# Layer-0 output-projection bias: split into three bf16 rows earlier, in a buffer of its own, with its loads and semaphores regrouped

A Trainium2 kernel in raw Bass, reviewed for correctness before it was run.

## The reference

~~~python
import numpy as np
import jax
import jax.numpy as jnp
def _softmax(x, axis=-1):
    return jax.nn.softmax(x, axis=axis)
def _gelu(x):
    return jax.nn.gelu(x, approximate=True)
def _silu(x):
    return jax.nn.silu(x)
def _sigmoid(x):
    return jax.nn.sigmoid(x)
def _layernorm(x, axis=-1, eps=1e-05):
    m = jnp.mean(x, axis=axis, keepdims=True)
    v = jnp.var(x, axis=axis, keepdims=True)
    return (x - m) / jnp.sqrt(v + eps)
def _scatter_add(tgt, idx, src, axis=0):
    return tgt.at[idx].add(src)
def _segment_sum(src, seg, n):
    return jax.ops.segment_sum(src, seg, n)
kernel_name = 'mk_sandwich_d2_jaxref_r8_42716a'
def setup_inputs(seed: int=0):
    np.random.seed(seed)
    _w = jnp.asarray
    def _L0_attn_setup():
        import jax, jax.numpy as jnp
        import numpy as np
        D_MODEL = 256
        N_HEADS = 16
        HEAD_DIM = D_MODEL // N_HEADS
        B, T = (2, 256)
        key = jax.random.key(seed)
        ks = jax.random.split(key, 9)
        s = 0.02
        x = jax.random.normal(ks[0], (B, T, D_MODEL), dtype=jnp.float32)
        Wq = jax.random.normal(ks[1], (N_HEADS, D_MODEL, HEAD_DIM), dtype=jnp.float32) * s
        bq = jax.random.normal(ks[2], (N_HEADS, HEAD_DIM), dtype=jnp.float32) * s
        Wk = jax.random.normal(ks[3], (N_HEADS, D_MODEL, HEAD_DIM), dtype=jnp.float32) * s
        bk = jax.random.normal(ks[4], (N_HEADS, HEAD_DIM), dtype=jnp.float32) * s
        Wv = jax.random.normal(ks[5], (N_HEADS, D_MODEL, HEAD_DIM), dtype=jnp.float32) * s
        bv = jax.random.normal(ks[6], (N_HEADS, HEAD_DIM), dtype=jnp.float32) * s
        Wo = jax.random.normal(ks[7], (D_MODEL, D_MODEL), dtype=jnp.float32) * s
        bo = jax.random.normal(ks[8], (D_MODEL,), dtype=jnp.float32) * s
        return {'x': x, 'Wq': Wq, 'bq': bq, 'Wk': Wk, 'bk': bk, 'Wv': Wv, 'bv': bv, 'Wo': Wo, 'bo': bo}
    _L0_attn_in = _L0_attn_setup()
    def _L0_ffn_setup():
        import jax, jax.numpy as jnp
        import numpy as np
        B, S, H = (1, 64, 256)
        I = 192
        E = 32
        K = 4
        SCALE = 1.8
        key = jax.random.key(seed)
        ks = jax.random.split(key, 9)
        init = lambda k, shape: jax.random.normal(k, shape, jnp.float32) * (1.0 / np.sqrt(shape[-1]))
        return {'x': jax.random.normal(ks[0], (B, S, H), jnp.float32), 'router_w': init(ks[1], (E, H)), 'router_b': jnp.zeros((E,), jnp.float32), 'gate_w': init(ks[2], (E, I, H)), 'up_w': init(ks[3], (E, I, H)), 'down_w': init(ks[4], (E, H, I)), 'shared_gate_w': init(ks[5], (I, H)), 'shared_up_w': init(ks[6], (I, H)), 'shared_down_w': init(ks[7], (H, I))}
    _L0_ffn_in = _L0_ffn_setup()
    def _L1_attn_setup():
        import jax, jax.numpy as jnp
        import numpy as np
        D_MODEL = 256
        NUM_HEADS = 16
        D_K = D_MODEL // NUM_HEADS
        SEQ = 256
        BATCH = 2
        THETA = 10000.0
        def _rope_tables(seq_len, d_k, theta, dtype):
            pos = jnp.arange(seq_len, dtype=dtype)[:, None]
            inv = theta ** (-(jnp.arange(0, d_k, 2, dtype=dtype) / d_k))
            ang = pos * inv
            sin = jnp.repeat(jnp.sin(ang), 2, axis=1)
            cos = jnp.repeat(jnp.cos(ang), 2, axis=1)
            return (sin, cos)
        def _apply_rope(x, sin, cos):
            xp = x.reshape(x.shape[:-1] + (x.shape[-1] // 2, 2))
            swapped = jnp.stack((-xp[..., 1], xp[..., 0]), axis=-1).reshape(x.shape)
            return x * cos + swapped * sin
        key = jax.random.key(seed)
        ks = jax.random.split(key, 5)
        s = 1.0 / np.sqrt(D_MODEL)
        return {'x': jax.random.normal(ks[0], (BATCH, SEQ, D_MODEL), jnp.float32), 'wq': jax.random.normal(ks[1], (D_MODEL, D_MODEL), jnp.float32) * s, 'wk': jax.random.normal(ks[2], (D_MODEL, D_MODEL), jnp.float32) * s, 'wv': jax.random.normal(ks[3], (D_MODEL, D_MODEL), jnp.float32) * s, 'wo': jax.random.normal(ks[4], (D_MODEL, D_MODEL), jnp.float32) * s}
    _L1_attn_in = _L1_attn_setup()
    def _L1_ffn_setup():
        import jax, jax.numpy as jnp
        import numpy as np
        B, S, H = (2, 256, 256)
        E, K, F = (32, 4, 176)
        FS = 704
        EPS = 1e-06
        CAP = 128
        key = jax.random.key(seed)
        ks = jax.random.split(key, 10)
        s = 0.02
        return {'hidden_states': jax.random.normal(ks[0], (B, S, H), jnp.float32), 'w_norm': 1.0 + 0.02 * jax.random.normal(ks[1], (H,), jnp.float32), 'w_router': s * jax.random.normal(ks[2], (H, E), jnp.float32), 'w_gate': s * jax.random.normal(ks[3], (E, H, F), jnp.float32), 'w_up': s * jax.random.normal(ks[4], (E, H, F), jnp.float32), 'w_down': s * jax.random.normal(ks[5], (E, F, H), jnp.float32), 'sw_gate': s * jax.random.normal(ks[6], (H, FS), jnp.float32), 'sw_up': s * jax.random.normal(ks[7], (H, FS), jnp.float32), 'sw_down': s * jax.random.normal(ks[8], (FS, H), jnp.float32), 'w_shared_gate': s * jax.random.normal(ks[9], (H, 1), jnp.float32)}
    _L1_ffn_in = _L1_ffn_setup()
    _d = {'L0_attn_x': _L0_attn_in['x'], 'L0_attn_Wq': _L0_attn_in['Wq'], 'L0_attn_bq': _L0_attn_in['bq'], 'L0_attn_Wk': _L0_attn_in['Wk'], 'L0_attn_bk': _L0_attn_in['bk'], 'L0_attn_Wv': _L0_attn_in['Wv'], 'L0_attn_bv': _L0_attn_in['bv'], 'L0_attn_Wo': _L0_attn_in['Wo'], 'L0_attn_bo': _L0_attn_in['bo'], 'L0_ffn_router_w': _L0_ffn_in['router_w'], 'L0_ffn_router_b': _L0_ffn_in['router_b'], 'L0_ffn_gate_w': _L0_ffn_in['gate_w'], 'L0_ffn_up_w': _L0_ffn_in['up_w'], 'L0_ffn_down_w': _L0_ffn_in['down_w'], 'L0_ffn_shared_gate_w': _L0_ffn_in['shared_gate_w'], 'L0_ffn_shared_up_w': _L0_ffn_in['shared_up_w'], 'L0_ffn_shared_down_w': _L0_ffn_in['shared_down_w'], 'L1_attn_wq': _L1_attn_in['wq'], 'L1_attn_wk': _L1_attn_in['wk'], 'L1_attn_wv': _L1_attn_in['wv'], 'L1_attn_wo': _L1_attn_in['wo'], 'L1_ffn_w_norm': _L1_ffn_in['w_norm'], 'L1_ffn_w_router': _L1_ffn_in['w_router'], 'L1_ffn_w_gate': _L1_ffn_in['w_gate'], 'L1_ffn_w_up': _L1_ffn_in['w_up'], 'L1_ffn_w_down': _L1_ffn_in['w_down'], 'L1_ffn_sw_gate': _L1_ffn_in['sw_gate'], 'L1_ffn_sw_up': _L1_ffn_in['sw_up'], 'L1_ffn_sw_down': _L1_ffn_in['sw_down'], 'L1_ffn_w_shared_gate': _L1_ffn_in['w_shared_gate']}
    _x0 = _d['L0_attn_x']
    _d['L0_attn_x'] = jax.random.normal(jax.random.fold_in(jax.random.key(seed), 1), (1, 1024, 256), dtype=_x0.dtype)
    del _x0
    return _d
def reference(L0_attn_x, L0_attn_Wq, L0_attn_bq, L0_attn_Wk, L0_attn_bk, L0_attn_Wv, L0_attn_bv, L0_attn_Wo, L0_attn_bo, L0_ffn_router_w, L0_ffn_router_b, L0_ffn_gate_w, L0_ffn_up_w, L0_ffn_down_w, L0_ffn_shared_gate_w, L0_ffn_shared_up_w, L0_ffn_shared_down_w, L1_attn_wq, L1_attn_wk, L1_attn_wv, L1_attn_wo, L1_ffn_w_norm, L1_ffn_w_router, L1_ffn_w_gate, L1_ffn_w_up, L1_ffn_w_down, L1_ffn_sw_gate, L1_ffn_sw_up, L1_ffn_sw_down, L1_ffn_w_shared_gate):
    def _L0_attn_ref(x, Wq, bq, Wk, bk, Wv, bv, Wo, bo):
        import jax, jax.numpy as jnp
        import numpy as np
        D_MODEL = 256
        N_HEADS = 16
        HEAD_DIM = D_MODEL // N_HEADS
        B, T = (2, 256)
        Bn, Tn, C = x.shape
        H, _, D = Wq.shape
        scale = D ** (-0.5)
        q = jnp.einsum('btc,hcd->bhtd', x, Wq) + bq[None, :, None, :]
        k = jnp.einsum('btc,hcd->bhtd', x, Wk) + bk[None, :, None, :]
        v = jnp.einsum('btc,hcd->bhtd', x, Wv) + bv[None, :, None, :]
        scores = jnp.einsum('bhtd,bhsd->bhts', q, k) * scale
        neg = jnp.finfo(scores.dtype).min
        causal = jnp.triu(jnp.full((Tn, Tn), neg, dtype=scores.dtype), k=1)
        probs = jax.nn.softmax(scores + causal, axis=-1)
        y = jnp.einsum('bhts,bhsd->bhtd', probs, v)
        y = y.transpose(0, 2, 1, 3).reshape(Bn, Tn, H * D)
        return y @ Wo + bo
    def _L0_ffn_ref(x, router_w, router_b, gate_w, up_w, down_w, shared_gate_w, shared_up_w, shared_down_w):
        import jax, jax.numpy as jnp
        import numpy as np
        B, S, H = (1, 64, 256)
        I = 192
        E = 32
        K = 4
        SCALE = 1.8
        b, s, h = x.shape
        xf = x.reshape(-1, h).astype(jnp.float32)
        logits = xf @ router_w.T + router_b
        top_vals, top_idx = jax.lax.top_k(logits, K)
        rw = jax.nn.softmax(top_vals, axis=-1) * SCALE
        combine = jnp.einsum('tke,tk->te', jax.nn.one_hot(top_idx, E, dtype=xf.dtype), rw)
        g = jax.nn.silu(jnp.einsum('th,eih->tei', xf, gate_w))
        u = jnp.einsum('th,eih->tei', xf, up_w)
        routed = jnp.einsum('tei,ehi,te->th', g * u, down_w, combine)
        sg = jax.nn.silu(xf @ shared_gate_w.T)
        su = xf @ shared_up_w.T
        shared = sg * su @ shared_down_w.T
        return (routed + shared).reshape(b, s, h)
    def _L1_attn_ref(x, wq, wk, wv, wo):
        import jax, jax.numpy as jnp
        import numpy as np
        D_MODEL = 256
        NUM_HEADS = 16
        D_K = D_MODEL // NUM_HEADS
        SEQ = 256
        BATCH = 2
        THETA = 10000.0
        def _rope_tables(seq_len, d_k, theta, dtype):
            pos = jnp.arange(seq_len, dtype=dtype)[:, None]
            inv = theta ** (-(jnp.arange(0, d_k, 2, dtype=dtype) / d_k))
            ang = pos * inv
            sin = jnp.repeat(jnp.sin(ang), 2, axis=1)
            cos = jnp.repeat(jnp.cos(ang), 2, axis=1)
            return (sin, cos)
        def _apply_rope(x, sin, cos):
            xp = x.reshape(x.shape[:-1] + (x.shape[-1] // 2, 2))
            swapped = jnp.stack((-xp[..., 1], xp[..., 0]), axis=-1).reshape(x.shape)
            return x * cos + swapped * sin
        B, S, D = x.shape
        H, dk = (NUM_HEADS, D_K)
        q = jnp.einsum('bsd,hkd->bhsk', x, wq.reshape(H, dk, D))
        k = jnp.einsum('bsd,hkd->bhsk', x, wk.reshape(H, dk, D))
        v = jnp.einsum('bsd,hkd->bhsk', x, wv.reshape(H, dk, D))
        sin, cos = _rope_tables(S, dk, THETA, x.dtype)
        q = _apply_rope(q, sin, cos)
        k = _apply_rope(k, sin, cos)
        scores = jnp.einsum('bhqk,bhsk->bhqs', q, k) / jnp.sqrt(jnp.asarray(dk, x.dtype))
        causal = jnp.triu(jnp.ones((S, S), dtype=bool), k=1)
        scores = jnp.where(causal, -jnp.inf, scores)
        attn = jax.nn.softmax(scores, axis=-1)
        out = jnp.einsum('bhqs,bhsv->bqhv', attn, v).reshape(B, S, H * dk)
        return jnp.einsum('bsf,df->bsd', out, wo)
    def _L1_ffn_ref(hidden_states, w_norm, w_router, w_gate, w_up, w_down, sw_gate, sw_up, sw_down, w_shared_gate):
        import jax, jax.numpy as jnp
        import numpy as np
        B, S, H = (2, 256, 256)
        E, K, F = (32, 4, 176)
        FS = 704
        EPS = 1e-06
        CAP = 128
        inp = hidden_states
        xf = inp.astype(jnp.float32)
        var = jnp.mean(xf * xf, axis=-1, keepdims=True)
        x = (w_norm * (xf * jax.lax.rsqrt(var + EPS))).astype(inp.dtype)
        Bq, Sq, Hq = x.shape
        x = x.reshape(-1, Hq)
        T = Bq * Sq
        logits = x @ w_router
        probs = jax.nn.softmax(logits.astype(jnp.float32), axis=-1)
        w_topk, sel = jax.lax.top_k(probs, K)
        w_topk = w_topk.astype(x.dtype)
        flat_e = sel.reshape(-1)
        order = jnp.argsort(flat_e)
        sorted_e = flat_e[order]
        counts = jnp.zeros((E,), jnp.int32).at[flat_e].add(1)
        starts = jnp.cumsum(counts) - counts
        pos = jnp.arange(T * K) - starts[sorted_e]
        tok = order // K
        valid = pos < CAP
        dest = jnp.where(valid, pos, CAP)
        buf = jnp.zeros((E, CAP + 1, Hq), x.dtype).at[sorted_e, dest].set(x[tok])
        buf = buf[:, :CAP]
        g = jnp.einsum('ech,ehf->ecf', buf, w_gate)
        u = jnp.einsum('ech,ehf->ecf', buf, w_up)
        y = jnp.einsum('ecf,efh->ech', jax.nn.silu(g) * u, w_down)
        wv = w_topk.reshape(-1)[order] * valid.astype(x.dtype)
        gath = y[sorted_e, jnp.minimum(pos, CAP - 1)]
        out = jnp.zeros((T, Hq), x.dtype).at[tok].add(gath * wv[:, None])
        sh = jax.nn.silu(x @ sw_gate) * (x @ sw_up) @ sw_down
        sh = jax.nn.sigmoid(x @ w_shared_gate) * sh
        out = out + sh
        return inp + out.reshape(Bq, Sq, Hq)
    x = L0_attn_x
    x = x + _layernorm(_L0_attn_ref(_layernorm(x, axis=-1), L0_attn_Wq, L0_attn_bq, L0_attn_Wk, L0_attn_bk, L0_attn_Wv, L0_attn_bv, L0_attn_Wo, L0_attn_bo), axis=-1)
    x = x + _layernorm(_L0_ffn_ref(_layernorm(x, axis=-1), L0_ffn_router_w, L0_ffn_router_b, L0_ffn_gate_w, L0_ffn_up_w, L0_ffn_down_w, L0_ffn_shared_gate_w, L0_ffn_shared_up_w, L0_ffn_shared_down_w), axis=-1)
    x = x + _layernorm(_L1_attn_ref(_layernorm(x, axis=-1), L1_attn_wq, L1_attn_wk, L1_attn_wv, L1_attn_wo), axis=-1)
    x = x + _layernorm(_L1_ffn_ref(_layernorm(x, axis=-1), L1_ffn_w_norm, L1_ffn_w_router, L1_ffn_w_gate, L1_ffn_w_up, L1_ffn_w_down, L1_ffn_sw_gate, L1_ffn_sw_up, L1_ffn_sw_down, L1_ffn_w_shared_gate), axis=-1)
    return x
_drawn_inputs = setup_inputs
def setup_inputs(seed=0):
    import zlib
    import numpy as np
    out = dict(_drawn_inputs(seed))
    spreads = {'L0_ffn_router_b': (0.0, 0.1)}
    factors = {'L0_attn_bq': 5.406,
     'L0_attn_bk': 8.0,
     'L1_ffn_w_norm': 8.0,
     'L1_ffn_w_router': 8.0,
     'L1_ffn_w_gate': 8.0,
     'L1_ffn_w_up': 8.0,
     'L1_ffn_w_down': 8.0,
     'L1_ffn_sw_gate': 8.0,
     'L1_ffn_sw_up': 8.0,
     'L1_ffn_sw_down': 8.0,
     'L1_ffn_w_shared_gate': 8.0}
    for name, (base, spread) in spreads.items():
        noise = np.random.default_rng([zlib.crc32(name.encode()), seed]).standard_normal(out[name].shape)
        drawn = base * np.exp(spread * noise) if base else spread * noise
        out[name] = jnp.asarray(drawn.astype(out[name].dtype))
    for name, factor in factors.items():
        out[name] = (out[name] * factor).astype(out[name].dtype)
    return out
~~~

## The kernel before

This version passed the check below.

Parts that the change does not touch are left out, as marked.

~~~python
import numpy as np
import concourse.bass as bass
from concourse import mybir
from contextlib import ExitStack
F32 = mybir.dt.float32
BF16 = mybir.dt.bfloat16
I32 = mybir.dt.int32
U32 = mybir.dt.uint32
ALU = mybir.AluOpType
ACT = mybir.ActivationFunctionType
AX = mybir.AxisListType
P = 128
T = 1024
NT = T // P
D = 256
KD = D // P
H = 16
DH = D // H
HG = 4
NG = H // HG
CH = 512
NC = T // CH
TPC = CH // P
E = 32
K = 4
SCALE = DH ** -0.5
LN_EPS = 1e-5
RMS_EPS = 1e-6
BIG = 1.0e30
SKIP = float(1 << 20)
CAP = 128
PARTS = 3
Q_PARTS = (0, 0, 0, 1, 1, 1, 2)
K_PARTS = (0, 1, 2, 0, 1, 2, 0)
COPY_ORDER = (((0, 0), (0, 1), (1, 0), (0, 2), (1, 1), (1, 2)), ((0, 0), (1, 0), (0, 1), (1, 1), (0, 2), (1, 2)))
LIST_AFTER = 10
HM = H // KD
NPROD = 7
KQ = NPROD * DH
NSH = 2
KX = KQ + NSH
GP = HG * DH
INTER = (192, 176)
SHARED = (192, 704)
HALF = P // 2
FULL = 1
SFULL = tuple(w // P for w in SHARED)
UPC = 2 * FULL + 1
EW = KD * UPC * P + D
SHARED_AT = (0, NC * (SFULL[0] + 1))
TILES = (64, 32)
NROWT = K * T // P
NTILE = (NROWT + E - 1, E)
E0 = (0, NTILE[0])
NR = (E, E + 1)
RING = 4
ROW_RING = 8
OUT_TILES = ((0, 3), (3, 5), (5, 7), (7, 8))
OUT_RING = 4
LAG = RING - 1
ROWS_EARLY = ROW_RING + 2 * LAG - 1
W_FIRST = 4
SPARE = 16
QUARTERS = 4
QT = NT // QUARTERS
QR = 32
QW = P // QR
ON_PE = ((2, 3, 6, 7), (6, 7))
# ... lines 69 to 76 left out
GATES_AT = D
W = D + K
RANKS, LISTS = 0, 1
PHASES = ((0, 0), (0, 1), (1, 0), (1, 1), (2, 0), (3, 0), (2, 1), (3, 1))
NPH = len(PHASES)
HEAD_START = 2
# ... lines 83 to 86 left out
STEPS = [(n, g, c, b) for n, (g, c) in enumerate(PHASES) for b in steps_of(c)]
NSTEP = len(STEPS)
PHASE_AT = [next(st for st, x in enumerate(STEPS) if x[0] == n) for n in range(NPH)] + [NSTEP]
TURN_STEP = 3
# ... lines 91 to 99 left out
MAX_UNITS = max_units()
NMAX = len(MAX_UNITS)
CHUNK_UNITS = [sum(u[1] < TPC * (c + 1) for u in MAX_UNITS) for c in range(NC)]
def part_chunk(u):
    return int(u >= CHUNK_UNITS[0])
RB = 3
PB = 3
OWN_AHEAD = 6
LATE_K = {4: (6, 0), 7: (6, 1), 10: (7, 0), 13: (7, 1)}
DEALT = ((((0, 1),), 0, 4), (((1, 0),), 3, 4), (((1, 1),), 4, 13), (((2, 0), (3, 0), (2, 1)), 13, 29), (((3, 1),), 29, 37))
ROWS_BEHIND = ((0, 1),)
ROWS_AT = {(1, 0): 5, (1, 1): 13, (2, 0): 18, (3, 0): 21, (2, 1): 29, (3, 1): 37}
ROWS_BY_ACT = 2
FRONT_AT = {(6, 4): (("yT", 0, 0), ("yT", 0, 1)), (6, 6): (("proj", 0, 0),), (6, 7): (("proj", 0, 1),),
# ... lines 114 to 140 left out
SCHEDULE = schedule()
REAR = (("turn", NPH - 1, 0), ("yT", 1, 0), ("yT", 1, 1), ("proj", 1, 0), ("proj", 1, 1), ("fT", 1, 0), ("fT", 1, 1),
        ("logits", 1, 0))
UNITS = [x for x in SCHEDULE if x[0] not in ("score", "weigh")] + list(REAR)
UNIT_NO = {x: n for n, x in enumerate(UNITS)}
# ... lines 146 to 149 left out
EMPTIED = [(emptier(x), sum(emptier(z) == emptier(x) for z in UNITS[:n + 1])) for n, x in enumerate(UNITS)]
DIAGONAL = [b >= TPC * c for _, _, c, b in STEPS]
def masked_steps(st):
    return sum(DIAGONAL[:st + 1])
NORMS = (("attention0a", TPC), ("attention0b", TPC), ("experts0b", 2), ("attention1", TPC), ("experts1b", TPC), ("sum1", NT))
NORMED = {name: sum(t for _, t in NORMS[:n]) for n, (name, _) in enumerate(NORMS)}
DVE_NORMS = (("experts0a", TPC), ("experts0b", 2), ("attention1", TPC))
DVE_NORMED = {name: sum(t for _, t in DVE_NORMS[:n]) for n, (name, _) in enumerate(DVE_NORMS)}
SCALES = ("attention0a", "attention0b", "experts0b", "attention1", "experts1b", "sum1")
SCALED = {name: n + 1 for n, name in enumerate(SCALES)}
DVE_PARTS = ((0, 0), (0, 1))
POOL_PARTS = ((1, 0), (1, 1))
TURNS = ("a0", "a1")
# ... lines 163 to 166 left out
UP_ORDER = (tuple(range(NC * (SFULL[0] + 1))), (0, 1, 2, 3, 5, 4) + tuple(range(6, NC * (SFULL[1] + 1))))
UP_POS = tuple({u: q for q, u in enumerate(o)} for o in UP_ORDER)
# ... lines 169 to 186 left out
def build(nc, a, out):
    ctx = ExitStack()
    with ctx:
        sems = {}
        def S(name):
            if name not in sems:
                sems[name] = ctx.enter_context(nc.semaphore(name))
# ... lines 194 to 201 left out
        def take_part(eng, L, m, j, part):
            eng.wait_ge(S(f"parts_p{part}_{L}"), 2 * m + j + 1)
            q = qkf(m, j)
            eng.tensor_tensor(q if part == 1 else by_rows(part_of(m, j, 2)), q, by_rows(part_of(m, j, part - 1)),
                              ALU.subtract)\
               .then_inc(left(L, m, j, part)[0], 1)
        def sb(name, shape, dt=F32):
            return ctx.enter_context(nc.sbuf_tensor(name, shape, dt))
        token_rows = [nc.dram_tensor(f"token_rows{L}", (T, D), F32).ap() for L in range(2)]
        outs = [nc.dram_tensor(f"outs{L}", (K * T + SPARE * TILES[0], D), F32).ap() for L in range(2)]
        xres = sb("xres", [P, NT, D])
        xn = sb("xn", [P, NT, W])
        xT = sb("xT", [P, KD, T])
        hb = sb("hb", [P, NT, D])
        identf = sb("identf", [P, P])
        identb = sb("identb", [P, P], BF16)
        mask_q = sb("mask_q", [P, P], BF16)
        before = sb("before", [P, P], BF16)
        ones = sb("ones", [P, P], BF16)
        stats = sb("stats", [P, NT, 6])
        mv = sb("mv", [P, NT, 2])
# ... lines 223 to 231 left out
        bias_qkv = sb("bias_qkv", [P, 3, KD])
        bias_o2 = sb("bias_o2", [1, 2, D])
        cos_t = sb("cos_t", [P, T])
        sin_t = sb("sin_t", [P, T])
        V = sb("V", [P, NT, H, 32])
        w_sgu = sb("w_sgu", [P, KD, 2 * SHARED[1]])
        w_sdn = sb("w_sdn", [P, SFULL[1] + 1, D])
        w_rt = sb("w_rt", [P, KD, E + 1])
        b_rt = sb("b_rt", [P, E])
        w_nm = sb("w_nm", [P, D])
        QA = sb("QA", [P, H, T], BF16)
        KA = sb("KA", [P, H, T], BF16)
        X = sb("X", [P, 10240])
        bias_parts = X[0:3 * 32, 7168:7168 + D].bitcast(BF16)
        bias_left = X[0:1, 7424:7424 + 2 * D]
        bias_mid = X[0:1, 7936:7936 + D].bitcast(BF16)
        def by_rows(t):
            return t.rearrange("p (c n) -> p c n", n=D)
        qk_first = w_sgu[:, :, :].rearrange("p k n -> p (k n)")[:, 0:2 * T].rearrange("p (j c n) -> p j c n", j=2, n=D)
        parts_first = X[:, 7168:10240].bitcast(BF16).rearrange("p (j r t) -> p j r t", j=2, r=PARTS)
        parts_k = sb("parts_k", [P, PARTS, T], BF16)
        parts_q = w_sdn[:, :, :].rearrange("p c n -> p (c n)").bitcast(BF16).rearrange("p (r t) -> p r t", r=PARTS)
        def qkf(m, j):
            return xn[:, TPC * j:TPC * (j + 1), 0:D] if m else qk_first[:, j, :, :]
        def part_of(m, j, part):
            return (parts_first[:, j, part, :], (parts_q, parts_k)[j][:, part, :])[m]
        probs = X[:, 0:PB * 2048].rearrange("p (n h t) -> p n h t", n=PB, h=HG)
        pv_sb = X[:, PB * 2048:PB * 2048 + 1024].rearrange("p (n t) -> p n t", n=2)
        y = hb
        swapped = X[:, 0:2 * T].rearrange("p (a t) -> p a t", a=2)
        by_cos = X[:, 2 * T:4 * T].rearrange("p (a t) -> p a t", a=2)
        swapped_late = hb[:, :, :].rearrange("p (j c) n -> p j (c n)", j=2)
        cos_late = X[:, PB * 2048:PB * 2048 + T]
        rden = sb("rden", [P, 2, TPC, HG])
# ... lines 266 to 268 left out
        QAf = QA[:, :, :].rearrange("p h t -> p (h t)").bitcast(F32)
        acts = (hb[:, :, :].rearrange("p t n -> p (t n)"), QAf)
        KAf = KA[:, :, :].rearrange("p h t -> p (h t)").bitcast(F32)
        erows = X[:, 0:OUT_RING * D].rearrange("p (r n) -> p r n", r=OUT_RING)
# ... lines 273 to 285 left out
        sums = [[t.rearrange("p (t n) -> p t n", t=NT) for t in (Vall[:, 2048:4096], X[:, 8192:10240], Vall[:, 0:2048], last)]
                for last in (hb[:, :, :].rearrange("p t n -> p (t n)"), X[:, 6144:8192])]
        onehot = X[:, 8192:9216].rearrange("p (t k e) -> p t k e", t=NT, k=K)
        prod = X[:, 9216:10240].rearrange("p (t k e) -> p t k e", t=NT, k=K)
# ... lines 290 to 353 left out
        ps = ctx.enter_context(nc.psum_tensor("ps", [P, 8, CH], F32))
        block = ctx.enter_context(nc.Block())
        @block.sync
        def _(sp):
# ... lines 358 to 364 left out
            def output_weights(L):
                sp.dma_start(w_o[:, :, :], a[f"wo{L}"].rearrange("(k p) n -> p k n", p=P)).then_inc(S("w_o"), 16)
            def row_of(dst, name, sem):
                n = dst.shape[1]
                sp.dma_start(dst[:, :], a[name].rearrange("(o n) -> o n", o=1).broadcast_to([P, n])).then_inc(sem, 16)
            def expert_constants(L):
                n, f = (2 * SFULL[L] + 1) * P, SFULL[L]
                sp.dma_start(w_rt[:, :, 0:NR[L]], a[f"router{L}"].rearrange("(k p) n -> p k n", p=P))\
                  .then_inc(S("w_router"), 16)
                sp.dma_start(w_sgu[:, :, 0:n], a[f"sgu{L}"]).then_inc(S("w_shared"), 16)
                sp.dma_start(w_sdn[:, 0:f, :], a[f"sdn{L}"][0:f * P, :].rearrange("(c p) n -> p c n", p=P))\
                  .then_inc(S("w_shared"), 16)
                sp.dma_start(w_sdn[0:SHARED[L] - f * P, f, :], a[f"sdn{L}"][f * P:SHARED[L], :])\
                  .then_inc(S("w_shared"), 16)
            def zero_outs():
                for k in range(K):
                    sp.dma_start(outs[1][k * T:(k + 1) * T, :].rearrange("(t p) d -> p t d", p=P),
                                 empty[:, 0:D].rearrange("p (o d) -> p o d", o=1).broadcast_to([P, NT, D]))\
                      .then_inc(S("outs_zero"), 16)
            attention_weights(0)
            sp.dma_start(bias_qkv[:, :, :], a["bqkv"]).then_inc(S("bias_qkv"), 16)
            for L in range(2):
                if L == 1:
                    sp.wait_ge(S("unit0"), UNIT_NO["proj", 1, 1] + 1)
                    attention_weights(1)
                    sp.wait_ge(S("e_down"), NTILE[0])
                if L == 0:
                    sp.wait_ge(S("consts"), 1)
                for x in range(NSH):
                    sp.dma_start(KA[KQ + x:KQ + x + 1, :, :], ones[:, :]).then_inc(S("k_ones"), 16)
                for m in range(KD):
                    for e in range(2):
                        g = 2 * m + e
                        for j, part in COPY_ORDER[m]:
# ... lines 399 to 401 left out
                            else:
                                sp.wait_ge(*left(L, m, j, 2))
                            for r in range(NPROD):
                                if those[r] == part:
                                    sp.dma_start(dst[r:KQ:NPROD, HG * g:HG * (g + 1), :],
                                                 part_of(m, j, part)[GP * e:GP * (e + 1), :])\
                                      .then_inc(S(f"qa_rows{L}_{g}"), 16)
                for n, (g, c) in enumerate(PHASES):
                    if n < ROWS_BY_ACT:
                        continue
                    sp.wait_ge(S(f"maxT{L}"), n + 1)
                    max_rows(sp, L, g, c)
                    if (g, c) == (1, 0):
                        output_weights(L)
                        if L == 0:
                            sp.dma_start(bias_o2[:, :, :], a["bo"].rearrange("(o a n) -> o a n", o=1, a=1)
                                         .broadcast_to([1, 2, D])).then_inc(S("bias_o"), 16)
                            row_of(b_rt, "router_b", S("bias_o"))
                            row_of(w_nm, "w_norm", S("bias_o"))
                            sp.dma_start(cos_t[:, :], a["cos"]).then_inc(S("rope"), 16)
                            sp.dma_start(sin_t[:, :], a["sin"]).then_inc(S("rope"), 16)
                            sp.wait_ge(S("empty"), 1)
                    if (g, c) == (2, 0):
                        for x in range(2, NG):
                            sp.wait_ge(S(f"qa_rows{L}_{x}"), 16 * 2 * NPROD)
                        expert_constants(L)
                if L == 0:
                    zero_outs()
                def expert_in(g, e):
                    sp.dma_start(w_ex[:, g % ROW_RING, :], a[f"ex{L}"][bass.ds(e, 1)].rearrange("o p n -> (o p) n"))\
                      .then_inc(S(f"w_{g % ROW_RING}"), 16)
# ... lines 433 to 499 left out
        def _(pool):
            ch = Chain(pool, S("pool_own"))
            ch.step(pool.memset(empty[:, :], 0.0))
            ch.step(pool.iota(lane[:, :], pattern=[[0, 1]], base=0, channel_multiplier=1,
                              allow_small_or_imprecise_dtypes=True))
            ch.step(pool.memset(row_limit[:, :], float(T)))
            ch.step(pool.memset(spare_row[:, :], float(2 * T)))
            for t in (identf, identb, mask_q):
                ch.step(pool.memset(t[:, :], 0.0))
            for t in (before, ones):
                ch.step(pool.memset(t[:, :], 1.0))
            ch.step(pool.memset(upto[:, :, :], 1.0))
            ch.step(pool.memset(minus, -float(E)))
            ch.step(pool.iota(iota_e[:, :], pattern=[[-1, E]], base=0, channel_multiplier=0,
                              allow_small_or_imprecise_dtypes=True))
            ch.step(pool.iota(iota_t[:, :], pattern=[[1, TILES[0]]], base=0, channel_multiplier=0,
                              allow_small_or_imprecise_dtypes=True))
            ch.step(pool.iota(iota_p[:, :], pattern=[[1, P]], base=0, channel_multiplier=0,
                              allow_small_or_imprecise_dtypes=True))
            ch.wait()
            pool.memset(empty[:, 0:1], 0.0).then_inc(S("empty"), 1)
            ch.step(pool.memset(row_limit[0:SPARE, :], 0.0))
            ch.step(pool.iota(spare_row[0:SPARE, :], pattern=[[SPARE, TILES[0]]], base=0, channel_multiplier=1,
                              allow_small_or_imprecise_dtypes=True))
            for t in (identf, identb):
                ch.step(pool.affine_select(out=t[:, :], in_=t[:, :], compare_op=ALU.not_equal, fill=1.0,
# ... lines 526 to 533 left out
            for j in range(QW):
                ch.link(pool.iota(q_no[QR * j:QR * (j + 1), :], pattern=[[0, 1]], base=j, channel_multiplier=QW,
                                  allow_small_or_imprecise_dtypes=True))
            ch.wait()
            pool.memset(empty[:, 0:1], 0.0).then_inc(S("consts"), 1)
            pool.wait_ge(S("consts"), 1)
            for L in range(2):
                if L == 1:
                    pool.wait_ge(S("e_down"), NTILE[0])
                if L == 0:
                    ch.link(pool.memset(V[:, :, :, DH + 1:], 0.0))
                    pool.memset(V[:, :, :, DH:DH + 1], 1.0).then_inc(S("v_pad"), 1)
                else:
                    pool.wait_ge(*left(1, 0, 1, 2))
                    for j in range(2):
                        pool.wait_ge(S("qk_sb1"), (2 + j + 1) * NC)
                        ch.step(pool.tensor_tensor(by_rows(cos_late), qkf(1, j), by_rows(cos_t[:, :]), ALU.mult))
                        pool.wait_ge(S("swapped"), j + 1)
                        ch.link(pool.tensor_tensor(by_rows(swapped_late[:, j, :]), by_rows(swapped_late[:, j, :]),
                                                   by_rows(sin_t[:, :]), ALU.mult))
                        pool.tensor_tensor(qkf(1, j), by_rows(cos_late), by_rows(swapped_late[:, j, :]), ALU.add)\
                            .then_inc(S("roped"), 1)
                        pool.wait_ge(S("roped"), 2 + j + 1)
                for j in range(2):
                    take_part(pool, L, 1, j, 1)
                for st, (_, _, c, b) in enumerate(STEPS):
                    if L == 0 and st == PHASE_AT[4]:
                        pool.wait_ge(S("qa_rows0_3"), 16 * 2 * NPROD)
                        pool.memset(bias_parts, 0.0).then_inc(S("bias_parts"), 1)
                    if not DIAGONAL[st]:
                        continue
                    if st in (2, 3):
                        take_part(pool, L, 1, st - 2, 2)
                    off = b * P - c * CH
                    block_p = probs[:, st % PB, :, off:off + P]
                    pool.wait_ge(S(f"exp{L}"), 2 * st + 2)
                    pool.affine_select(out=block_p, in_=block_p, compare_op=ALU.is_ge, fill=0.0, base=0,
                                       pattern=[[0, HG], [1, P]], channel_multiplier=-1).then_inc(S(f"masked{L}"), 1)
                pool.wait_ge(S(f"unit{L}"), UNIT_NO["proj", 1, 1] + 1)
                f = SFULL[L]
                if L == 0:
# ... lines 575 to 581 left out
                def rows_in(i):
# ... lines 583 to 585 left out
                    pool.indirect_dma_start(
                        out=rows[:, g % ROW_RING, :], out_offset=None, in_=token_rows[L],
                        in_offset=bass.IndirectOffsetOnAxis(ap=row_of_slot[L][:, i:i + 1], axis=0),
                        bounds_check=T - 1, oob_is_err=False).then_inc(S(f"rows_{g % ROW_RING}"), 16)
                def rows_to_outs(i):
                    g = E0[L] + i
                    pool.wait_ge(S("e_sb"), g + 1)
                    pool.indirect_dma_start(
                        out=outs[L], out_offset=bass.IndirectOffsetOnAxis(ap=token[L][:, i:i + 1], axis=0),
                        in_=erows[:, g % OUT_RING, :], in_offset=None,
                        bounds_check=K * T + SPARE * TILES[0] - 1, oob_is_err=False)\
                        .then_inc(S(f"written_{g % OUT_RING}"), 16)
                if L == 0:
# ... lines 599 to 627 left out
        def _(pe):
# ... lines 629 to 639 left out
            for L in range(2):
# ... lines 641 to 673 left out
                def unit(x):
                    n = UNIT_NO[x]
                    bank = bank_of(x)
                    if n >= RB:
                        pe.wait_ge(*out_of(UNITS[n - RB]))
                    if x[0] == "max":
                        _, g, u = x
                        _, i, h0, nh, s0, w = MAX_UNITS[u]
                        for j in range(nh):
                            h = HG * g + h0 + j
                            diag = s0 + w == (i + 1) * P
                            mm = pe.matmul(ps[:, bank, j * w:(j + 1) * w], QA[0:KQ, h, i * P:(i + 1) * P],
                                           KA[0:KQ, h, s0:s0 + w], start=True, stop=not diag)
                            if diag:
                                mm = pe.matmul(ps[:, bank, (j + 1) * w - P:(j + 1) * w], identb[:, :], mask_q[:, :],
                                               start=False, stop=True)
                    elif x[0] == "rows":
                        _, g, c = x
                        pe.wait_ge(S(f"neg_max{L}"), PHASES.index((g, c)) + 1)
                        for i in range(TPC):
                            mm = pe.matmul(ps[0:NSH * HG, bank, i * P:(i + 1) * P],
                                           nb[:, TPC * c + i, :, :].rearrange("p a h -> p (a h)"), identb[:, :],
                                           start=True, stop=True)
                    elif x[0] == "turn":
                        pe.wait_ge(S(f"pv_sb{L}"), x[1] + 1)
                        for i in range(TPC):
                            mm = pe.transpose(ps[:, bank, i * P:(i + 1) * P], pv_sb[:, x[1] % 2, i * P:(i + 1) * P],
                                              identf[:, :])
                    elif x[0] == "yT":
                        _, c, k = x
                        pe.wait_ge(*out_of(("turn", PHASES.index((NG - 1, c)), 0)))
                        for i in range(TPC):
                            mm = pe.transpose(ps[:, bank, i * P:(i + 1) * P], y[:, TPC * c + i, k * P:(k + 1) * P], identf[:, :])
                    elif x[0] == "proj":
                        _, c, j = x
                        pe.wait_ge(*out_of(("yT", c, 0)))
                        pe.wait_ge(*out_of(("yT", c, 1)))
                        pe.wait_ge(S("w_o"), 16 * (L + 1))
                        if L == 0:
                            pe.wait_ge(S("bias_parts"), 2)
                            pe.matmul(ps[:, bank, :], ones[0:3 * 32, :], bias_parts, start=True, stop=False)
                        for z in range(2):
                            i = TPC * c + 2 * j + z
                            for k in range(KD):
                                mm = pe.matmul(ps[:, bank, z * D:(z + 1) * D], xT[:, k, i * P:(i + 1) * P], w_o[:, k, :],
                                               start=(k == 0 and L == 1),
                                               stop=(k == KD - 1 and (L == 1 or z == 1)))
                    elif x[0] == "fT":
                        _, c, k = x
                        if L == 1:
                            pe.wait_ge(S("xn_f1"), TPC * (c + 1))
                        elif c == 0:
                            pe.wait_ge(S("normed_dve"), DVE_NORMED["experts0a"] + TPC)
# ... lines 727 to 729 left out
                        for i in range(TPC):
                            mm = pe.transpose(ps[:, bank, i * P:(i + 1) * P], xn[:, TPC * c + i, k * P:(k + 1) * P], identf[:, :])
                    else:
                        _, c, _ = x
# ... lines 734 to 736 left out
                        for i in range(TPC):
                            for k in range(KD):
                                mm = pe.matmul(ps[:, bank, i * NR[L]:(i + 1) * NR[L]],
                                               xT[:, k, (TPC * c + i) * P:(TPC * c + i + 1) * P], w_rt[:, k, 0:NR[L]],
                                               start=(k == 0), stop=(k == KD - 1))
                    mm.then_inc(S(f"unit{L}"), 1)
                def scores(st, p):
# ... lines 744 to 749 left out
                    for x in range(2):
                        h = HG * g + 2 * p + x
                        mm = pe.matmul(ps[:, 4 + 2 * p + x, off:CH], KA[0:KX, h, b * P:(b + 1) * P],
                                       QA[0:KX, h, c * CH + off:(c + 1) * CH], start=True, stop=True)
                    mm.then_inc(S(f"sc{L}"), 1)
                def weigh(st):
# ... lines 756 to 766 left out
                for x in SCHEDULE:
                    if x[0] == "max" and x[2] == 0:
                        pe.wait_ge(S(f"qa_rows{L}_{x[1]}"), 16 * 2 * NPROD)
                    if x == ("score", 0, 0):
                        pe.wait_ge(S(f"v_sb{L}"), NT)
# ... lines 772 to 821 left out
                if L == 0:
                    for j in range(NT):
                        mm = pe.matmul(ps[0:E, LISTS, 0:1], picked[:, j, :], ones[:, 0:1], start=(j == 0), stop=(j == NT - 1))
                    mm.then_inc(S("counts"), 1)
                for i in range(NT):
                    for j in range(i + 1):
                        mm = pe.matmul(ps[:, RANKS, i * E:(i + 1) * E], (ones if j < i else before)[:, :],
                                       picked[:, j, :], start=(j == 0), stop=(j == i))
                mm.then_inc(S(f"ranks{L}"), 1)
# ... lines 831 to 865 left out
                if L == 0:
                    pe.wait_ge(S("seg_of"), 1)
                    pe.wait_ge(S("dest_done"), 1)
                    pe.matmul(ps[:, RANKS, 0:4 * TILES[0]], ones_f[0:E, :], seg_of.rearrange("p a n -> p (a n)"),
                              start=True, stop=True).then_inc(S("seg_ps"), 1)
                    list_tokens()
                    pe.wait_ge(S("zero_rest"), 1 + 4)
# ... lines 873 to 972 left out
        def _(act):
            for L in range(2):
# ... lines 975 to 989 left out
                if L == 1:
                    act.wait_ge(S("summed0"), 1)
                    act.wait_ge(S("planes_ps"), len(ON_PE[0]))
                    nc.scalar.activation(V[:, :, :, DH + 1:].rearrange("p t h d -> p (t h) d"),
                                         empty[:, 0:1].rearrange("p (a b) -> p a b", a=1)
                                         .broadcast_to([P, NT * H, 32 - DH - 1]), ACT.Copy).then_inc(S("v_pad"), 1)
                    nc.scalar.activation(V[:, :, :, DH:DH + 1].rearrange("p t h d -> p (t h d)"), ones[:, 0:NT * H], ACT.Copy)\
                      .then_inc(S("v_pad"), 1)
# ... lines 998 to 1067 left out
                def pv_copy(n):
                    act.wait_ge(S(f"pv{L}"), PHASE_AT[n + 1])
                    if n >= 2:
                        act.wait_ge(S(f"unit{L}"), UNIT_NO["turn", n - 2, 0] + 1)
# ... lines 1072 to 1191 left out
        def _(dve):
# ... lines 1193 to 1231 left out
            def norm_here(i, dst):
                return v.tensor_scalar(dst, xres[:, i, :], mv[:, i, 0:1], rstd[:, i:i + 1], ALU.subtract, ALU.mult)
            def xT_copy():
                for k in range(KD):
# ... lines 1236 to 1238 left out
            for L in range(2):
# ... lines 1240 to 1257 left out
                        dve.wait_ge(S("qk_sb1"), (j + 1) * NC)
                        ch.link(turn_pairs(j, 0))
                        if j == 1:
                            take_part(dve, 1, 0, 0, 1)
                        ch.step(v.tensor_tensor(by_sin, by_sin, by_rows(sin_t[:, :]), ALU.mult))
                        ch.link(v.tensor_tensor(by_rows(by_cos[:, j, :]), q, by_rows(cos_t[:, :]), ALU.mult))
                        v.tensor_tensor(q, by_rows(by_cos[:, j, :]), by_sin, ALU.add).then_inc(S("roped"), 1)
                if L == 0:
                    take_part(dve, 0, 0, 0, 1)
                take_part(dve, L, 0, 0, 2)
                take_part(dve, L, 0, 1, 1)
                take_part(dve, L, 0, 1, 2)
                def turn_later(j):
                    dve.wait_ge(S("qk_sb1"), (2 + j + 1) * NC)
                    turn_pairs(j, 1).then_inc(S("swapped"), 1)
                if L == 1:
                    turn_later(0)
                def in_bank(i):
                    return ps[:, UNIT_NO["proj", i // TPC, i % TPC // 2] % RB, i % 2 * D:(i % 2 + 1) * D]
                def take_unit(x):
                    n = UNIT_NO[x]
                    dve.wait_ge(S(f"unit{L}"), n + 1)
                    if x[0] == "max":
                        _, g, u = x
                        part, i, h0, nh, _, w = MAX_UNITS[u]
# ... lines 1283 to 1287 left out
                        if u + 1 in CHUNK_UNITS:
# ... lines 1289 to 1294 left out
                            v.scalar_tensor_tensor(nb[:, its, 1, :], mx[:, 1, its, :], -1.0, nb[:, its, 0, :],
                                                   ALU.mult, ALU.subtract).then_inc(S(f"neg_max{L}"), 1)
                            if L == 1 and (g, c) == (0, 0):
                                turn_later(1)
                    elif x[0] == "turn":
# ... lines 1300 to 1302 left out
                        v.tensor_tensor(
                            y[:, TPC * c:TPC * (c + 1), HG * DH * g:HG * DH * (g + 1)].rearrange(
                                "p i (h d) -> p i h d", h=HG),
                            t[:, :, :, 0:DH],
                            rden[:, x[1] % 2, :, :].rearrange("p i (h o) -> p i h o", o=1).broadcast_to([P, TPC, HG, DH]),
                            ALU.mult).then_inc(S(f"unit_out{L}"), 1)
                    elif x[0] in ("yT", "fT"):
# ... lines 1310 to 1321 left out
                    else:
# ... lines 1323 to 1325 left out
                        if L == 0:
                            v.tensor_tensor(lg[:, t0:t1, 0:E], lps,
                                            b_rt[:, :].rearrange("p (o e) -> p o e", o=1).broadcast_to([P, TPC, E]), ALU.add)\
                             .then_inc(S("unit_out0"), 1)
                        else:
# ... lines 1331 to 1347 left out
                def by_norm(i):
                    v.scalar_tensor_tensor(xn[:, i, 0:D], hb[:, i, :], msq[:, i:i + 1], w_nm[:, :], ALU.mult, ALU.mult)\
                     .then_inc(S("xn_f1"), 1)
                def pick(c):
# ... lines 1352 to 1365 left out
                    ch.link(v.tensor_tensor(
                        onehot[:, t0:t1],
                        iota_e[:, :].rearrange("p (a b e) -> p a b e", a=1, b=1).broadcast_to([P, TPC, K, E]),
                        (minus, minus_up)[L][:, t0:t1, 0:K].rearrange("p t (k o) -> p t k o", o=1).broadcast_to([P, TPC, K, E]),
                        ALU.is_equal))
                    with nc.allow_low_precision(reason="zeros and ones"):
                        v.tensor_reduce(picked[:, t0:t1, :], onehot[:, t0:t1].rearrange("p t k e -> p t e k"), AX.X,
                                        ALU.add).then_inc(S(f"picked{L}"), 1)
                def out_of(x):
                    by, n = EMPTIED[UNIT_NO[x]]
                    return S(f"{by}{L}"), n
                for x in UNITS[:-len(REAR)]:
                    if x[0] == "rows":
                        continue
                    take_unit(x)
                    if L == 0 and x == ("turn", 4, 0):
                        bias = bias_o2[:, :, :].rearrange("o a n -> o (a n)")
                        dve.wait_ge(S("bias_o"), 48)
                        dve.wait_ge(S("bias_parts"), 1)
                        ch.link(v.tensor_copy(bias_parts[0:1, :], bias))
                        ch.link(v.tensor_tensor(bias_left, bias, bias_parts[0:1, :], ALU.subtract))
                        ch.link(v.tensor_copy(bias_mid, bias_left))
                        ch.step(v.tensor_copy(bias_parts[32:33, :], bias_mid))
                        ch.link(v.tensor_tensor(bias_left, bias_left, bias_mid, ALU.subtract))
                        v.tensor_copy(bias_parts[64:65, :], bias_left).then_inc(S("bias_parts"), 1)
                    if x == ("proj", 0, 1):
                        add_output(0)
                        scales(0, TPC)
                        if L == 0:
                            for i in range(TPC):
                                norm_here(i, xn[:, i, 0:D]).then_inc(S("normed_dve"), 1)
                        else:
                            rms(0, TPC)
                            for i in range(TPC):
                                ch.step(norm_here(i, hb[:, i, :]))
                            for i in range(TPC):
                                ch.wait(back=TPC - 1 - i)
# ... lines 1403 to 1446 left out
                def top_less():
                    if L == 1:
                        ch.link(v.tensor_tensor(prod[:, :, :, :], onehot[:, :, :, :],
                                                lg[:, :, 0:E].rearrange("p t (o e) -> p t o e", o=1)
                                                .broadcast_to([P, NT, K, E]), ALU.mult))
                        ch.link(v.tensor_reduce(gate[:, :, :], prod[:, :, :, :], AX.X, ALU.add))
                    ins = v.tensor_tensor(gate[:, :, :], top[:, :, 0:K] if L == 0 else gate[:, :, :], top[:, :, 0:1].broadcast_to([P, NT, K]), ALU.subtract)
                    ins.then_inc(S(f"less_top{L}"), 1)
                    if L == 1:
                        v.tensor_tensor(gall[:, :, :], lg[:, :, 0:E], top[:, :, 0:1].broadcast_to([P, NT, E]), ALU.subtract)\
                         .then_inc(S("less_top1"), 1)
                def gates():
# ... lines 1459 to 1463 left out
                    v.tensor_tensor(xn[:, :, GATES_AT:W], gate[:, :, :],
                                    gsum[:, :].rearrange("p (t o) -> p t o", o=1).broadcast_to([P, NT, K]), ALU.mult)\
                     .then_inc(S("gates"), 1)
                    dve.wait_ge(S("gates"), L + 1)
# ... lines 1468 to 1478 left out
                if L == 0:
# ... lines 1480 to 1484 left out
                    ch.link(v.tensor_scalar(span_i, span_i, 5, None, ALU.arith_shift_right))
                    ch.link(v.tensor_tensor(count_i, span_i[:, 1:2], span_i[:, 0:1], ALU.subtract))
                    v.tensor_scalar(count_i, count_i, 2, None, ALU.arith_shift_right).then_inc(S("span"), 1)
                    ins = v.tensor_tensor(dest[:, :, :], rank,
                                          tbeg[:, :].rearrange("p (o e) -> p o e", o=1).broadcast_to([P, NT, E]), ALU.add)
                else:
                    ch.step(v.tensor_scalar(dest[:, :, :], rank, CAP - 0.5, SKIP, ALU.is_gt, ALU.mult))
                    ch.link(v.tensor_scalar(tbeg[:, :], iota_e[:, :], -float(CAP), None, ALU.mult))
                    ch.link(v.tensor_tensor(dest[:, :, :], dest[:, :, :], rank, ALU.add))
                    ins = v.tensor_tensor(dest[:, :, :], dest[:, :, :],
                                          tbeg[:, :].rearrange("p (o e) -> p o e", o=1).broadcast_to([P, NT, E]), ALU.add)
                ins.then_inc(S("dest_done"), 1)
                dve.wait_ge(S("dest_done"), L + 1)
                ch.link(v.tensor_tensor(prod[:, :, :, :], onehot[:, :, :, :],
                                        dest[:, :, :].rearrange("p t (o e) -> p t o e", o=1)
                                        .broadcast_to([P, NT, K, E]), ALU.mult))
                ch.link(v.tensor_reduce(slot[:, :, :], prod[:, :, :, :], AX.X, ALU.add))
                parts = token_parts
# ... lines 1503 to 1681 left out
def kernel(**inputs):
# ... lines 1683 to 1723 left out
    d["cos"] = np.tile(np.repeat(np.cos(ang).T, HG, axis=0), (2, 1)).astype(np.float32)
    d["sin"] = np.tile(np.repeat((np.sin(ang) * sign).T, HG, axis=0), (2, 1)).astype(np.float32)
    nc = bacc.Bacc("TRN2", target_bir_lowering=False, num_devices=1)
    arrays, args = {}, {}
    for name, x in d.items():
        x = np.ascontiguousarray(x)
        arrays[f"in_{name}"] = x
        args[name] = nc.dram_tensor(f"in_{name}", x.shape, mybir.dt.from_np(x.dtype), kind="ExternalInput").ap()
    out = nc.dram_tensor("out_x", (T, D), F32, kind="ExternalOutput").ap()
# ... lines 1733 to 1736 left out
~~~

## The change

The layer-0 output bias is added by a matmul of ones against three bf16 rows that together carry the fp32 bias. The change takes the zeroing and splitting of those rows out of the middle of the attention phases and does them at the start, where the Vector engine has just finished its query and key parts. `bias_parts` gets its own SBUF tensor, the two short temporaries borrow `hb`, and `bo` is loaded up front under `bias_o`. The router bias and norm weight keep their late load under a new semaphore, `row_params`.

~~~diff
--- before.py
+++ after.py
@@ -241,11 +241,12 @@
         w_nm = sb("w_nm", [P, D])
         QA = sb("QA", [P, H, T], BF16)
         KA = sb("KA", [P, H, T], BF16)
         X = sb("X", [P, 10240])
-        bias_parts = X[0:3 * 32, 7168:7168 + D].bitcast(BF16)
-        bias_left = X[0:1, 7424:7424 + 2 * D]
-        bias_mid = X[0:1, 7936:7936 + D].bitcast(BF16)
+        bias_parts = sb("bias_parts", [3 * 32, 2 * D], BF16)
+        hbf = hb[:, :, :].rearrange("p t n -> p (t n)")
+        bias_left = hbf[0:1, 0:2 * D]
+        bias_mid = hbf[0:1, 2 * D:3 * D].bitcast(BF16)
         def by_rows(t):
             return t.rearrange("p (c n) -> p c n", n=D)
         qk_first = w_sgu[:, :, :].rearrange("p k n -> p (k n)")[:, 0:2 * T].rearrange("p (j c n) -> p j c n", j=2, n=D)
         parts_first = X[:, 7168:10240].bitcast(BF16).rearrange("p (j r t) -> p j r t", j=2, r=PARTS)
@@ -382,8 +383,10 @@
                                  empty[:, 0:D].rearrange("p (o d) -> p o d", o=1).broadcast_to([P, NT, D]))\
                       .then_inc(S("outs_zero"), 16)
             attention_weights(0)
             sp.dma_start(bias_qkv[:, :, :], a["bqkv"]).then_inc(S("bias_qkv"), 16)
+            sp.dma_start(bias_o2[:, :, :], a["bo"].rearrange("(o a n) -> o a n", o=1, a=1)
+                         .broadcast_to([1, 2, D])).then_inc(S("bias_o"), 16)
             for L in range(2):
                 if L == 1:
                     sp.wait_ge(S("unit0"), UNIT_NO["proj", 1, 1] + 1)
                     attention_weights(1)
@@ -413,12 +416,10 @@
                     max_rows(sp, L, g, c)
                     if (g, c) == (1, 0):
                         output_weights(L)
                         if L == 0:
-                            sp.dma_start(bias_o2[:, :, :], a["bo"].rearrange("(o a n) -> o a n", o=1, a=1)
-                                         .broadcast_to([1, 2, D])).then_inc(S("bias_o"), 16)
-                            row_of(b_rt, "router_b", S("bias_o"))
-                            row_of(w_nm, "w_norm", S("bias_o"))
+                            row_of(b_rt, "router_b", S("row_params"))
+                            row_of(w_nm, "w_norm", S("row_params"))
                             sp.dma_start(cos_t[:, :], a["cos"]).then_inc(S("rope"), 16)
                             sp.dma_start(sin_t[:, :], a["sin"]).then_inc(S("rope"), 16)
                             sp.wait_ge(S("empty"), 1)
                     if (g, c) == (2, 0):
@@ -542,8 +543,9 @@
                     pool.wait_ge(S("e_down"), NTILE[0])
                 if L == 0:
                     ch.link(pool.memset(V[:, :, :, DH + 1:], 0.0))
                     pool.memset(V[:, :, :, DH:DH + 1], 1.0).then_inc(S("v_pad"), 1)
+                    pool.memset(bias_parts[:, :], 0.0).then_inc(S("bias_parts"), 1)
                 else:
                     pool.wait_ge(*left(1, 0, 1, 2))
                     for j in range(2):
                         pool.wait_ge(S("qk_sb1"), (2 + j + 1) * NC)
@@ -556,11 +558,8 @@
                         pool.wait_ge(S("roped"), 2 + j + 1)
                 for j in range(2):
                     take_part(pool, L, 1, j, 1)
                 for st, (_, _, c, b) in enumerate(STEPS):
-                    if L == 0 and st == PHASE_AT[4]:
-                        pool.wait_ge(S("qa_rows0_3"), 16 * 2 * NPROD)
-                        pool.memset(bias_parts, 0.0).then_inc(S("bias_parts"), 1)
                     if not DIAGONAL[st]:
                         continue
                     if st in (2, 3):
                         take_part(pool, L, 1, st - 2, 2)
@@ -710,9 +709,9 @@
                         pe.wait_ge(*out_of(("yT", c, 1)))
                         pe.wait_ge(S("w_o"), 16 * (L + 1))
                         if L == 0:
                             pe.wait_ge(S("bias_parts"), 2)
-                            pe.matmul(ps[:, bank, :], ones[0:3 * 32, :], bias_parts, start=True, stop=False)
+                            pe.matmul(ps[:, bank, :], ones[0:3 * 32, :], bias_parts[:, :], start=True, stop=False)
                         for z in range(2):
                             i = TPC * c + 2 * j + z
                             for k in range(KD):
                                 mm = pe.matmul(ps[:, bank, z * D:(z + 1) * D], xT[:, k, i * P:(i + 1) * P], w_o[:, k, :],
@@ -1266,8 +1265,18 @@
                     take_part(dve, 0, 0, 0, 1)
                 take_part(dve, L, 0, 0, 2)
                 take_part(dve, L, 0, 1, 1)
                 take_part(dve, L, 0, 1, 2)
+                if L == 0:
+                    bias = bias_o2[:, :, :].rearrange("o a n -> o (a n)")
+                    dve.wait_ge(S("bias_o"), 16)
+                    dve.wait_ge(S("bias_parts"), 1)
+                    ch.link(v.tensor_copy(bias_parts[0:1, :], bias))
+                    ch.link(v.tensor_tensor(bias_left, bias, bias_parts[0:1, :], ALU.subtract))
+                    ch.link(v.tensor_copy(bias_mid, bias_left))
+                    ch.step(v.tensor_copy(bias_parts[32:33, :], bias_mid))
+                    ch.link(v.tensor_tensor(bias_left, bias_left, bias_mid, ALU.subtract))
+                    v.tensor_copy(bias_parts[64:65, :], bias_left).then_inc(S("bias_parts"), 1)
                 def turn_later(j):
                     dve.wait_ge(S("qk_sb1"), (2 + j + 1) * NC)
                     turn_pairs(j, 1).then_inc(S("swapped"), 1)
                 if L == 1:
@@ -1378,17 +1387,9 @@
                     if x[0] == "rows":
                         continue
                     take_unit(x)
                     if L == 0 and x == ("turn", 4, 0):
-                        bias = bias_o2[:, :, :].rearrange("o a n -> o (a n)")
-                        dve.wait_ge(S("bias_o"), 48)
-                        dve.wait_ge(S("bias_parts"), 1)
-                        ch.link(v.tensor_copy(bias_parts[0:1, :], bias))
-                        ch.link(v.tensor_tensor(bias_left, bias, bias_parts[0:1, :], ALU.subtract))
-                        ch.link(v.tensor_copy(bias_mid, bias_left))
-                        ch.step(v.tensor_copy(bias_parts[32:33, :], bias_mid))
-                        ch.link(v.tensor_tensor(bias_left, bias_left, bias_mid, ALU.subtract))
-                        v.tensor_copy(bias_parts[64:65, :], bias_left).then_inc(S("bias_parts"), 1)
+                        dve.wait_ge(S("row_params"), 32)
                     if x == ("proj", 0, 1):
                         add_output(0)
                         scales(0, TPC)
                         if L == 0:
~~~

## The check

The check is the build for the chip, then a run in the instruction-level simulator with its race detector on. The run must end, and the outputs must be finite and agree with the reference within bounds. The ways it can end:

A. it passes
B. a data race: two accesses to the same memory (SBUF, PSUM or DRAM) that nothing orders, a PSUM bank conflict among them
C. a semaphore race: a wait that different increments can meet, or an increment or clear that is not ordered with a wait and can change what the wait sees
D. deadlock or hang: instructions wait on each other for ever, whether the build finds the cycle, the simulator stops, or the run times out
E. NaN or inf turns up in an output or on the way
F. wrong values: finite, but they differ from the reference by more than the check allows
G. a read of memory that was never written or still holds another tile's data, or an access out of bounds
H. the build refuses the kernel: no space, an operand or instruction that the hardware rules do not allow, or a check of the builder such as low-precision accumulation
I. the chip stops the program with an error

## The review, before the run

**`bias_parts`, the buffer.** It is now `sb("bias_parts", [3 * 32, 2 * D], BF16)` and aliases nothing.
- Pool zeroes it right after the `V` pads and increments `bias_parts` to 1.
- DVE waits for 1, writes rows 0, 32 and 64, and its last copy increments to 2.
- PE reads it after `pe.wait_ge(S("bias_parts"), 2)`.
- The copies to rows 0 and 32 complete before the last copy issues, because a `ch.link` follows each.
- There are exactly two increments, and DVE's own comes after its wait, so neither wait can be met by the wrong one.

**`bias_o` and `row_params`.** `bias_o` now gets one DMA of 16 against a wait for 16. `row_params` gets two DMAs, 32, against a wait for 32 at `("turn", 4, 0)`. That is the point where the old wait for 48 stood, ahead of the visible uses of `b_rt` and `w_nm`. Every shown wait on `bias_o` is changed. An omitted wait for 48 would hang, but the visible consumers of `b_rt` and `w_nm` all run on DVE after that turn.

**Deadlock.** DVE now stalls early on two producers. SP issues the `bo` load before its layer loop. Pool's memset follows only constants, its own chain and the `V` memsets. In the code shown, neither waits for DVE beforehand.

**`bias_left` and `bias_mid` in `hb`.** They use partition 0, floats 0–511 and 512–767, the first three token tiles of `y`.
- The visible layer-0 users of `hb` come later: `y` from turn 0, `acts[0]` and `sums`. `swapped_late` belongs to layer 1.
- `y` is written by DVE itself. The last read of `bias_left` precedes it in DVE program order, with many max units in between. Those units pass through `unit_out` to PE and back through `unit`.
- If an omitted line normalised the attention input into `hb`, the preceding `take_part(dve, 0, 0, 1, 2)` would already depend on projections of all 1024 tokens, hence on every transpose.
- Both temporaries are written before they are read.

**Ordering lost with Pool's old wait.** Pool no longer waits for `qa_rows0_3`, so DVE no longer inherits that order.
- `onehot` and `prod` reuse X[8192:10240], which overlaps `parts_first`. PE waits for `qa_rows{L}_{g}` before each group's first max, and DVE takes those units.
- Layer-0 expert norms overwrite `xn`, the source of the `m=1` parts. SP waits on Pool's parts before the row copies, and PE waits on those copies, so the order reaches DVE.
- Pool itself waits for `proj 1 1` before its gathers.
- Each of these orders holds without the removed wait.

**Shapes and dtypes.** `hbf[0:1, 2*D:3*D].bitcast(BF16)` gives 512 bf16 elements, equal to `bias_left`. Slice-then-bitcast already worked on `X`, and rearrange-then-bitcast on `w_sdn`. The two-input subtractions start on partition 0 for both inputs, so no pair of SBUF inputs straddles quadrants. The matmul is K=96, M=128, N=512, one full PSUM bank, as before.

**Numerics.** The arithmetic is unchanged: high, middle and low bf16 pieces in rows 0, 32 and 64, zeros elsewhere.

**SBUF space, the least trusted place.** The new tensor costs 1024 bytes on every partition, although it names only 96. The visible allocations sum to about 193 kB: QA and KA 65536, X 40960, V 16384, the four activation buffers 32896, `w_sgu` 11264, `w_sdn` and `parts_k` 12288, the tables 8192, the rest small. The Trainium skill's SBUF page gives about 208 KiB usable, 212992 bytes. The omitted allocations (attention weights, routing tables, statistics) must fit in about 20 kB. Heavy aliasing suggests the margin is small, and putting the temporaries in `hb` suggests the author was counting it. The lines shown do not settle this.

Chances: A 86%, B 4%, C 1%, D 2%, E 0.5%, F 1%, G 0.5%, H 4.5%, I 0.5%.

Forecast: A

## The result

The version passed the check. It also gave the right result on a Trainium2 chip.

## Which parts matter

Each of these was run through the same check:

- the change without its part at lines 417 to 546 (from `sp.dma_start(bias_o2[:, :, :], a["bo"].rearrange("(o a n) -> o a n", o`) of the kernel before: deadlocked ("DeadlockException: Deadlock detected! / simulate(): machine quiescent with 66 timeline(s) still parked — deadlock: /   core 0 I-105: parked on SemWait { wait: SyncWait { sync_type: semaphore, id: 107, ant_name: Some("parts_p1_0"), wait_mode: sem_ge_imm, wait_value: Some(4), wait_reg: None }, receive_overhead_ns: 0 }")
- the change without its part at lines 1270 to 1390 (from `def turn_later(j):`) of the kernel before: deadlocked ("DeadlockException: Deadlock detected! / simulate(): machine quiescent with 28 timeline(s) still parked — deadlock: /   core 0 I-10146: parked on SemWait { wait: SyncWait { sync_type: semaphore, id: 104, ant_name: Some("bias_o"), wait_mode: sem_ge_imm, wait_value: Some(48), wait_reg: None }, receive_overhead_ns: 11 }")

## Why

**Pool zeroes the rows before its first shown wait on another engine.** The line `pool.memset(bias_parts[:, :], 0.0).then_inc(S("bias_parts"), 1)` stands right behind the `V` pads and ahead of `take_part(pool, L, 1, j, 1)`. DVE reaches `dve.wait_ge(S("bias_parts"), 1)` after its own four layer-0 parts and before its first `take_unit`.

The first partial run is in line with this dependence. Without lines 417 to 546 the early memset is missing. The old one stays removed, because it lies behind line 546 and belongs to another part. Nothing then raises `bias_parts` to 1, since DVE's only increment of it follows its wait. That run also leaves `row_params` without its loads, but DVE's wait for them stands later, at `("turn", 4, 0)`.

The run deadlocked. The waiter printed is on `parts_p1_0` with value 4. In the code shown, only Pool's `take_part` with m=1, j=1, part 1 waits for that. It comes after the memset's place in Pool's order. DVE's starved wait comes before all of its units. The lines joining DVE's stall to the missing fourth increment are left out, so that link is inferred.

A nearby slip would be to move the DVE block and leave Pool's memset inside the `STEPS` loop. By the code, Pool would first pass diagonal steps that wait on `exp0`. Those steps need scores, whose max rows need DVE units (not run).

**The loads are counted by consumer.** `bias_o` now receives one DMA, 16, and DVE waits for 16. `row_params` receives two, 32, and DVE waits for 32 at `("turn", 4, 0)`, where the old wait stood. The second partial run kept the old DVE block with the new loads. It deadlocked on `bias_o` with value 48, which one early load cannot reach. The loads and the waits had to change together.

**The buffer had to leave `X`.** The old `bias_parts` at `X[0:3 * 32, 7168:7168 + D]` lies inside `parts_first`, which starts at column 7168. The old `bias_left` and `bias_mid` lie there too. An early memset on the old address could have met live query parts (not run). The tensor of its own also explains why Pool's wait on `qa_rows0_3` could go.

**The temporaries in `hb`.** They cover floats 0 to 767 of partition 0, which are token tiles 0 to 2 of `y`. DVE writes and last reads them ahead of `turn_later`. The first shown write to `y` is DVE's own, in a later `turn` unit. The passing run had the race detector on and reported nothing.

**Values.** The memset covers all 96 rows, and DVE then writes rows 0, 32 and 64. PE waits for `bias_parts` at 2, which only DVE's last copy supplies. The split arithmetic is unchanged. Without the zeros, 93 rows would be unwritten and the matmul would read them. No run shows this, because the semaphore stops the kernel first.

**Space.** The new tensor takes 1024 bytes per partition. The build accepted it; how much room is left is not shown.

## On a chip

The version also gave the right result on a Trainium2 chip, so the simulator pass is borne out there by that result. One hazard to check for on a chip is one DVE instruction reading what the one before wrote, which the Trainium skill's Vector engine page says can return stale data without a wait. The `ch.link` calls along the split stand there, though the definition of `Chain` is in left-out lines.

## The review in hindsight

The forecast was right. The deciding step was "In the code shown, neither waits for DVE beforehand", said of SP's load of `bo` and Pool's memset. The first partial run fits it: with the early memset gone, the kernel deadlocked.

The count "one DMA of 16 against a wait for 16" was the other load-bearing step, with its warning that a remaining wait for 48 would hang. The second partial run printed exactly that wait.

The place trusted least, SBUF space, held. The review said openly that the shown lines could not settle it, and the build did.

One thing could have been sharper. The review did not say that the old addresses lie inside `parts_first`, which is why the early zeroing needs memory outside it. That follows from the two printed lines for `bias_parts` and `parts_first`.

## What to carry to other kernels

When setup work moves earlier, move its producers with it, and check that each stands before the first wait in its engine that needs the consumer's progress. When loads are regrouped over semaphores, recount every wait on the old name; here one remaining wait for 48 against 16 increments deadlocked. A buffer that shared memory with another must also be checked against what is live at the new time.
